# A change to a kernel

A Trainium2 kernel in Tile for eight cores. Each change is traced through the code before it is run; then its result is given, and at the end why.

## The inputs

From the reference program:

~~~python
kernel_name = 'mk_prb_d1_jaxref_r8_66ae17'
_drawn_inputs = setup_float32
def setup_float32(seed: int=0):
    np.random.seed(seed)
    _w = jnp.asarray
    def _L0_attn_setup():
        import jax, jax.numpy as jnp
        import numpy as np
        HIDDEN = 256
        HEADS = 16
        HEAD_DIM = HIDDEN // HEADS
        NEG = -10000000000.0
        key = jax.random.key(0)
        k1, k2, k3 = jax.random.split(key, 3)
        x = jax.random.normal(k1, (2, 256, HIDDEN), dtype=jnp.float32)
        w_qkv = jax.random.normal(k2, (HIDDEN, 3 * HIDDEN), dtype=jnp.float32) / np.sqrt(HIDDEN)
        w_out = jax.random.normal(k3, (HIDDEN, HIDDEN), dtype=jnp.float32) / np.sqrt(HIDDEN)
        return {'x': x, 'w_qkv': w_qkv, 'w_out': w_out}
    _L0_attn_in = _L0_attn_setup()
    def _L0_ffn_setup():
        import jax, jax.numpy as jnp
        import numpy as np
        BF16 = jnp.bfloat16
        E4M3 = jnp.float8_e4m3fn
        FEATURES = 256
        HIDDEN = 1024
        B, S = (4, 256)
        def _qdot(x, w, out_dtype=BF16):
            return jnp.dot(x.astype(E4M3), w.astype(E4M3), preferred_element_type=out_dtype)
        key = jax.random.key(0)
        k1, k2, k3 = jax.random.split(key, 3)
        x = jax.random.normal(k1, (B, S, FEATURES), dtype=BF16)
        w_gating = jax.random.normal(k2, (2, FEATURES, HIDDEN), dtype=jnp.float32) / np.sqrt(FEATURES)
        w_linear = jax.random.normal(k3, (HIDDEN, FEATURES), dtype=jnp.float32) / np.sqrt(HIDDEN)
        return {'x': x, 'w_gating': w_gating, 'w_linear': w_linear}
    _L0_ffn_in = _L0_ffn_setup()
    _d = {'L0_attn_x': _L0_attn_in['x'], 'L0_attn_w_qkv': _L0_attn_in['w_qkv'], 'L0_attn_w_out': _L0_attn_in['w_out'], 'L0_ffn_w_gating': _L0_ffn_in['w_gating'], 'L0_ffn_w_linear': _L0_ffn_in['w_linear']}
    _x0 = _d['L0_attn_x']
    _d['L0_attn_x'] = jax.random.normal(jax.random.fold_in(jax.random.key(0), 1), (16, 256, 256), dtype=_x0.dtype)
    del _x0
    return _d
def setup_float32(seed=0):
    import zlib
    import numpy as np
    out = dict(_drawn_inputs(seed))
    spreads = {}
    factors = {}
    for name, (base, spread) in spreads.items():
        noise = np.random.default_rng([zlib.crc32(name.encode()), seed]).standard_normal(out[name].shape)
        drawn = base * np.exp(spread * noise) if base else spread * noise
        out[name] = jnp.asarray(drawn.astype(out[name].dtype))
    for name, factor in factors.items():
        out[name] = (out[name] * factor).astype(out[name].dtype)
    return out
def setup_inputs():
    return {k: jnp.asarray(v).astype(jnp.bfloat16) for k, v in setup_float32(0).items()}
~~~

## The kernel

This version passes the check below.

~~~python
import contextlib
import math
from concourse import mybir
from concourse.libnrt import (
    PhysicalAddress,
    get_dma_mask_from_physical,
    logical_to_physical_core_id,
)
from concourse.masks import make_identity
ACT = mybir.ActivationFunctionType
ALU = mybir.AluOpType
ENG = mybir.EngineType
BF = mybir.dt.bfloat16
F16 = mybir.dt.float16
F32 = mybir.dt.float32
I16 = mybir.dt.int16
I32 = mybir.dt.int32
GRID = 1.5 * 2.0**30
DOWN, UP = 2.0**-8, 2.0**8
ALL8 = ("core_a", "core_b", "hbm")
def input_shard_spec():
    return {
        "L0_attn_x": (ALL8, None, None),
        "L0_ffn_w_gating": (None, None, ALL8),
        "L0_ffn_w_linear": (ALL8, None),
    }
def kernel(tc, ins, outs):
    nc = tc.nc
    x, w_qkv, w_out = ins["L0_attn_x"], ins["L0_attn_w_qkv"], ins["L0_attn_w_out"]
    w_gat, w_lin = ins["L0_ffn_w_gating"], ins["L0_ffn_w_linear"]
    out = outs[0]
    groups = [list(range(8))]
    def grid(o, i):
        nc.vector.tensor_scalar(out=o, in0=i, scalar1=GRID, scalar2=GRID, op0=ALU.add, op1=ALU.subtract)
    def scale(eng, o, i, s):
        eng.tensor_scalar(out=o, in0=i, scalar1=s, scalar2=None, op0=ALU.mult)
    with contextlib.ExitStack() as es:
        sb = es.enter_context(tc.sbuf_pool(name="sb", bufs=1))
        wk = es.enter_context(tc.sbuf_pool(name="wk", bufs=2))
        ps = es.enter_context(tc.psum_pool(name="ps", bufs=8))
        xs = [sb.tile([128, 2, 256], BF, name=f"xs{b}") for b in range(2)]
        xr = x.rearrange("b (q p) f -> p b q f", p=128)
        nc.sync.dma_start(out=xs[0][:], in_=xr[:, 0])
        nc.scalar.dma_start(out=xs[1][:], in_=xr[:, 1])
        wsh = sb.tile([128, 6, 128], BF, name="wsh")
        wgr = w_gat.rearrange("g (k p) n -> p g k n", p=128)
        wq = sb.tile([128, 2, 768], BF, name="wq")
        nc.sync.dma_start(out=wq[:], in_=w_qkv.rearrange("(k p) n -> p k n", p=128))
        nc.scalar.dma_start(out=wsh[:, 0:2, :], in_=wgr[:, 1])
        nc.sync.dma_start(out=wsh[:, 2:4, :], in_=wgr[:, 0])
        nc.sync.dma_start(out=wsh[:, 4:6, :], in_=w_lin.rearrange("p (a n) -> p a n", a=2))
        wo = sb.tile([128, 2, 256], BF, name="wo")
        nc.sync.dma_start(out=wo[:], in_=w_out.rearrange("(k p) n -> p k n", p=128))
        es.enter_context(tc.manual_schedule(engines={ENG.PE, ENG.DVE, ENG.Activation, ENG.Pool}))
        nc.scalar.preload_act_table_set("natural_log_exp_and_others")
        epst = sb.tile([128, 1], F32, name="epst")
        nc.vector.memset(epst[:], 1e-5)
        lnd = sb.tile([128, 1], F32, name="lnd")
        nc.vector.memset(lnd[:], math.log(DOWN))
        warm = sb.tile([128, 512], BF, name="warm")
        nc.vector.memset(warm[:], 0.0)
        pidx = sb.tile([128, 1], I32, name="pidx")
        nc.gpsimd.iota(pidx[:], pattern=[[0, 1]], base=0, channel_multiplier=1)
        podd = sb.tile([128, 1], I32, name="podd")
        nc.vector.tensor_scalar(out=podd[:], in0=pidx[:], scalar1=4, scalar2=1,
                                op0=ALU.logical_shift_right, op1=ALU.bitwise_and)
        ident16 = sb.tile([128, 128], F16, name="ident16")
        make_identity(nc, ident16[:])
        mh = [sb.tile([128, 1], F32, name=f"mh{i}") for i in range(2)]
        nc.vector.tensor_copy(out=mh[1][:], in_=podd[:])
        nc.vector.tensor_scalar(out=mh[0][:], in0=mh[1][:], scalar1=-1.0, scalar2=1.0, op0=ALU.mult, op1=ALU.add)
        va = [sb.tile([128, 2, 16, 18], BF, name=f"va{b}") for b in range(2)]
        for b in range(2):
            nc.gpsimd.memset(va[b][:, :, :, 16:18], DOWN)
        ident = sb.tile([128, 128], BF, name="ident")
        nc.gpsimd.tensor_copy(out=ident[:], in_=ident16[:])
        ones = sb.tile([128, 1], BF, name="ones")
        nc.vector.memset(ones[:], 1.0)
        w1 = sb.tile([128, 8, 2, 128], F16, name="w1")
        w2 = sb.tile([128, 8, 4, 128], F16, name="w2")
        land = [sb.tile([128, 8, 256], BF, name=f"land{t}") for t in range(4)]
        res = [sb.tile([128, 256], BF, name=f"res{t}") for t in range(4)]
        cc = es.enter_context(
            tc.collective(replica_groups=groups, shared_outs=[w1[:], w2[:]] + [e[:] for e in land], sems=6)
        )
        def heat(n, w=512):
            pw = ps.tile([128, 512], F32, name="pw", tag="s")
            for _ in range(n):
                nc.tensor.matmul(out=pw[:, 0:w], lhsT=warm[:, 0:128], rhs=warm[:, 0:w], start=True, stop=True)
        xh = [sb.tile([128, 2, 256], F16, name=f"xh{b}") for b in range(2)]
        xnT = [sb.tile([128, 2, 256], F16, name=f"xnT{b}") for b in range(2)]
        xq = [sb.tile([128, 2, 256], F16, name=f"xq{b}") for b in range(2)]
        qT = {(i, b, j): sb.tile([128, 256], BF, name=f"qT{i}{b}{j}") for i in range(2) for b in range(2) for j in range(2)}
        kT = {(b, j): sb.tile([128, 256], BF, name=f"kT{b}{j}") for b in range(2) for j in range(2)}
        mvs = {}
        pts = {}
        def stats(b):
            st = wk.tile([128, 2, 6], F32, name="st")
            mv = wk.tile([128, 2, 2], F32, name="mv")
            rs = wk.tile([128, 2], F32, name="rs")
            for q in range(2):
                nc.vector.bn_stats(out=st[:, q, :], in_=xs[b][:, q, :])
            mvs[b] = (st, mv, rs)
        def moments(b):
            st, mv, rs = mvs[b]
            for q in range(2):
                nc.vector.bn_aggr(out=mv[:, q, :], in_=st[:, q, :])
            nc.scalar.activation(out=rs[:], in_=mv[:, :, 1], func=ACT.Ln, bias=epst[:], scale=1.0)
            nc.scalar.activation(out=rs[:], in_=rs[:], func=ACT.Exp, scale=-0.5, bias=lnd[:])
        def norm(b):
            _, mv, rs = mvs[b]
            for q in range(2):
                nc.vector.tensor_scalar(out=xh[b][:, q, :], in0=xs[b][:, q, :], scalar1=mv[:, q, 0:1],
                                        scalar2=rs[:, q : q + 1], op0=ALU.subtract, op1=ALU.mult)
        def flip(b):
            pts[b] = ps.tile([128, 2, 256], F16, name="pt", tag="s")
            for q in range(2):
                for k in range(2):
                    nc.tensor.transpose(out=pts[b][:, k, q * 128 : (q + 1) * 128],
                                        in_=xh[b][:, q, k * 128 : (k + 1) * 128], identity=ident16[:])
        def qk(b, j, split=False):
            pqk = [ps.tile([128, 2, 256], F32, name="pqk", tag="s") for _ in range(1 + split)]
            pqk = [t[:, i, :] for i, t in zip(range(2), (pqk[0], pqk[-1]))]
            for i, c in enumerate((256, 0)):
                for k in range(2):
                    nc.tensor.matmul(out=pqk[i], lhsT=wq[:, k, c + 128 * j : c + 128 * j + 128],
                                     rhs=xnT[b][:, k, :], start=(k == 0), stop=(k == 1))
            return pqk
        def qmask(eng, i, b, j, pqk):
            if eng is nc.scalar:
                eng.activation(out=qT[i, b, j][:], in_=pqk[1], func=ACT.Copy, scale=mh[i][:])
            else:
                eng.tensor_scalar(out=qT[i, b, j][:], in0=pqk[1], scalar1=mh[i][:], scalar2=None, op0=ALU.mult)
        def kcopy(b, j, pqk):
            nc.vector.tensor_copy(out=kT[b, j][:], in_=pqk[0])
        def vproj(b):
            pv = ps.tile([128, 2, 256], F32, name="pv", tag="s")
            for u in range(2):
                for k in range(2):
                    nc.tensor.matmul(out=pv[:, u, :], lhsT=xnT[b][:, k, u * 128 : (u + 1) * 128],
                                     rhs=wq[:, k, 512:768], start=(k == 0), stop=(k == 1))
            return pv
        def vcopy(b, pv):
            nc.vector.tensor_copy(out=va[b][:, :, :, 0:16], in_=pv[:].rearrange("p u (h d) -> p u h d", h=16))
        ff1 = [sb.tile([128, 8, 256], BF, name=f"ff1{b}") for b in range(2)]
        attn = [sb.tile([128, 2, 16, 16], BF, name=f"attn{b}") for b in range(2)]
        rsum = sb.tile([128, 2, 2, 16], F32, name="rsum")
        Pt = {}
        mask = dict(compare_op=ALU.is_ge, fill=0.0, base=0, channel_multiplier=-1)
        def scores(b, d):
            P = Pt[b, d] = wk.tile([128, 4, 512], BF, name="P", bufs=6)
            s = [ps.tile([128, 512], F32, name="s", tag="s") for _ in range(4)]
            w = 256 if d < 2 else 128
            parts = [(j, h) for j in ((d,) if d < 2 else (0, 1)) for h in range(2)]
            for n, (j, h) in enumerate(parts):
                for r in range(4):
                    rr = slice(32 * r, 32 * r + 32)
                    nc.tensor.matmul(out=s[r][:, n * w : (n + 1) * w], lhsT=kT[b, j][rr, 256 - w : 384 - w],
                                     rhs=qT[h, b, j][rr, 256 - w : 256], start=True, stop=True)
            for r in range(4):
                nc.scalar.activation(out=P[:, r, :], in_=s[r][:], func=ACT.Exp, scale=0.25 * UP * UP)
                if r % 2:
                    m = P[:, r - 1 : r + 1, :].rearrange("p r (n q) -> p (r n) q", q=w)[:, :, 0:128]
                    nc.gpsimd.affine_select(out=m, in_=m, pattern=[[0, 1024 // w], [1, 128]], **mask)
        def weighted(b, j):
            O = ps.tile([128, 2, 8, 17], F32, name="O", tag="s")
            for r in range(4):
                for h in range(2):
                    g = 2 * r + h
                    hd = 8 * j + g
                    nc.tensor.matmul(out=O[:, 0, g, :], lhsT=Pt[b, j][:, r, h * 256 : h * 256 + 128],
                                     rhs=va[b][:, 0, hd, 0:17], start=True, stop=True)
                    nc.tensor.matmul(out=O[:, 1, g, :], lhsT=Pt[b, j][:, r, h * 256 + 128 : h * 256 + 256],
                                     rhs=va[b][:, 0, hd, 0:17], start=True, stop=False)
                    c = (2 * j + h) * 128
                    nc.tensor.matmul(out=O[:, 1, g, :], lhsT=Pt[b, 2][:, r, c : c + 128],
                                     rhs=va[b][:, 1, hd, 0:17], start=False, stop=True)
            rl = rsum[:, b, :, 8 * j : 8 * j + 8]
            nc.vector.reciprocal(out=rl, in_=O[:, :, :, 16])
            nc.vector.tensor_tensor(out=attn[b][:, :, 8 * j : 8 * j + 8, :], in0=O[:, :, :, 0:16],
                                    in1=rl.unsqueeze(3).broadcast_to([128, 2, 8, 16]), op=ALU.mult)
        def up(b, m2):
            pf = ps.tile([128, 2, 256], F32, name="pf", tag="s")
            for i in range(2):
                for k in range(2):
                    nc.tensor.matmul(out=pf[:, i, :], lhsT=w1[:, 2 * m2 + i, k, :], rhs=xq[b][:, k, :],
                                     start=(k == 0), stop=(k == 1))
            scale(nc.vector, ff1[b][:, 2 * m2 : 2 * m2 + 2, :], pf[:], UP)
        act = [[sb.tile([128, 4, 128], F16, name=f"act{t}{h}") for h in range(2)] for t in range(4)]
        gl = {}
        def gate(t, h):
            pf = ps.tile([128, 4, 128], F32, name="pg", tag="s")
            for i in range(4):
                for k in range(2):
                    nc.tensor.matmul(out=pf[:, i, :], lhsT=w2[:, 4 * h + i, k, :],
                                     rhs=xq[t // 2][:, k, (t % 2) * 128 : (t % 2) * 128 + 128],
                                     start=(k == 0), stop=(k == 1))
            g = gl[t, h] = wk.tile([128, 4, 128], BF, name="g", bufs=8)
            nc.scalar.activation(out=g[:], in_=pf[:], func=ACT.Gelu_apprx_tanh, scale=UP * UP)
        def glu(t):
            for h in range(2):
                nc.vector.tensor_tensor(out=act[t][h][:], in0=gl[t, h][:],
                                        in1=ff1[t // 2][:, 4 * h : 4 * h + 4, (t % 2) * 128 : (t % 2) * 128 + 128],
                                        op=ALU.mult)
            for h in range(2):
                grid(act[t][h][:].bitcast(I16), act[t][h][:].bitcast(I16))
        wos = sb.tile([128, 2, 256], BF, name="wos")
        attnT = [sb.tile([128, 2, 256], BF, name=f"attnT{b}") for b in range(2)]
        pt2 = {}
        def turn(b, evac=True):
            pt = pt2[b] = ps.tile([128, 2, 256], BF, name="pt2", tag="s")
            for k in range(2):
                for q in range(2):
                    nc.tensor.transpose(out=pt[:, k, q * 128 : (q + 1) * 128],
                                        in_=attn[b][:, q, 8 * k : 8 * k + 8, :].rearrange("p h d -> p (h d)"),
                                        identity=ident[:])
            if evac:
                turned(b)
        def turned(b):
            nc.vector.tensor_copy(out=attnT[b][:], in_=pt2[b][:])
        py = {}
        def outproj(t):
            py[t] = ps.tile([128, 256], F32, name="py", tag="s")
            for k in range(2):
                nc.tensor.matmul(out=py[t][:], lhsT=attnT[t // 2][:, k, (t % 2) * 128 : (t % 2) * 128 + 128],
                                 rhs=wos[:, k, :], start=(k == 0), stop=False)
        def down(t):
            for m in range(8):
                nc.tensor.matmul(out=py[t][:], lhsT=act[t][m // 4][:, m % 4, :],
                                 rhs=w2[:, m, 2:4, :].rearrange("p a n -> p (a n)"), start=False, stop=(m == 7))
        def finish(t):
            nc.vector.scalar_tensor_tensor(out=res[t][:], in0=py[t][:], scalar=UP * UP, in1=xs[t // 2][:, t % 2, :],
                                           op0=ALU.mult, op1=ALU.add)
        okm = sb.tile([128, 64], BF, name="okm")
        count = sb.tile([1, 1], I32, name="count")
        def check():
            r = rsum[:].rearrange("p b t h -> p (b t h)")
            scale_ok = dict(out=okm[:], in0=r)
            nc.vector.tensor_scalar(scalar1=1e-30, scalar2=None, op0=ALU.is_ge, **scale_ok)
            nc.vector.scalar_tensor_tensor(scalar=1e30, in1=okm[:], op0=ALU.is_le, op1=ALU.mult, **scale_ok)
        def tally():
            pc = ps.tile([1, 64], F32, name="pc", tag="s")
            nc.tensor.matmul(out=pc[:], lhsT=ones[:], rhs=okm[:], start=True, stop=True)
            return pc
        def tallied(pc):
            with nc.allow_low_precision(reason="a count of at most 8192 is exact"):
                nc.vector.tensor_reduce(out=count[:], in_=pc[:], axis=mybir.AxisListType.X, op=ALU.add)
        hm = sb.tile([128, 4], F32, name="hm")
        def guarded(b, j, h):
            q = wk.tile([128, 4, 256], BF, name="gq")
            nc.vector.tensor_tensor(out=q[:], in0=qT[h, b, j][:].unsqueeze(1).broadcast_to([128, 4, 256]),
                                    in1=hm[:].unsqueeze(2).broadcast_to([128, 4, 256]), op=ALU.mult)
            s = [ps.tile([128, n, 512 // n], F32, name="gs", tag="s") for n in (2, 2, 4)]
            for i in range(2):
                nc.tensor.matmul(out=s[i][:], lhsT=kT[b, j][:, 0:128], rhs=q[:, 2 * i : 2 * i + 2, :],
                                 start=True, stop=True)
            nc.tensor.matmul(out=s[2][:], lhsT=kT[b, j][:, 128:256], rhs=q[:, :, 128:256], start=True, stop=True)
            def causal(lo, hi):
                for m in (lo[:, :, 0:128], hi):
                    nc.gpsimd.affine_select(out=m, in_=m, pattern=[[0, 4], [1, 128]], compare_op=ALU.is_ge, fill=-1e30,
                                            base=0, channel_multiplier=-1)
            lo = wk.tile([128, 4, 256], F32, name="glo")
            hi = wk.tile([128, 4, 128], F32, name="ghi")
            for i in range(2):
                nc.scalar.activation(out=lo[:, 2 * i : 2 * i + 2, :], in_=s[i][:], func=ACT.Copy)
            nc.scalar.activation(out=hi[:], in_=s[2][:], func=ACT.Copy)
            causal(lo, hi[:])
            nc.vector.tensor_tensor(out=lo[:, :, 128:256], in0=lo[:, :, 128:256], in1=hi[:], op=ALU.max)
            tr = wk.tile([128, 32, 32], F32, name="gtr")
            nc.vector.transpose(out=tr[:].rearrange("p c k -> p (c k)"), in_=lo[:].rearrange("p r q -> p (r q)"))
            m1 = wk.tile([128, 32], F32, name="gm1")
            nc.vector.tensor_reduce(out=m1[:], in_=tr[:], axis=mybir.AxisListType.X, op=ALU.max)
            m4 = wk.tile([32, 4, 32], F32, name="gm4")
            for a in range(4):
                nc.vector.tensor_copy(out=m4[:, a, :], in_=m1[32 * a : 32 * a + 32, :])
            mx = wk.tile([32, 32], F32, name="gmx")
            nc.vector.tensor_reduce(out=mx[:], in_=m4[:].rearrange("p a c -> p c a"), axis=mybir.AxisListType.X,
                                    op=ALU.max)
            mb = wk.tile([32, 32, 32], F32, name="gmb")
            nc.vector.tensor_copy(out=mb[:], in_=mx[:].unsqueeze(2).broadcast_to([32, 32, 32]))
            mt = wk.tile([128, 4, 256], F32, name="gmt")
            nc.vector.transpose(out=mt[0:32].rearrange("p r q -> p (r q)"), in_=mb[:].rearrange("p c k -> p (c k)"))
            for a in range(1, 4):
                nc.vector.tensor_copy(out=mt[32 * a : 32 * a + 32], in_=mt[0:32])
            dl = wk.tile([128, 4, 256], F32, name="gdl")
            dh = wk.tile([128, 4, 128], F32, name="gdh")
            for i in range(2):
                nc.vector.tensor_tensor(out=dl[:, 2 * i : 2 * i + 2, :], in0=s[i][:], in1=mt[:, 2 * i : 2 * i + 2, :],
                                        op=ALU.subtract)
            nc.vector.tensor_tensor(out=dh[:], in0=s[2][:], in1=mt[:, :, 128:256], op=ALU.subtract)
            causal(dl, dh[:])
            pl = wk.tile([128, 4, 256], BF, name="gpl")
            ph = wk.tile([128, 4, 128], BF, name="gph")
            nc.scalar.activation(out=pl[:], in_=dl[:], func=ACT.Exp, scale=0.25 * UP * UP)
            nc.scalar.activation(out=ph[:], in_=dh[:], func=ACT.Exp, scale=0.25 * UP * UP)
            O = ps.tile([128, 2, 4, 17], F32, name="go", tag="s")
            for r in range(4):
                hd = 8 * j + 2 * r + h
                for u in range(2):
                    nc.tensor.matmul(out=O[:, u, r, :], lhsT=pl[:, r, u * 128 : (u + 1) * 128],
                                     rhs=va[b][:, 0, hd, 0:17], start=True, stop=u == 0)
                nc.tensor.matmul(out=O[:, 1, r, :], lhsT=ph[:, r, :], rhs=va[b][:, 1, hd, 0:17],
                                 start=False, stop=True)
            rl = wk.tile([128, 2, 4], F32, name="grl")
            nc.vector.reciprocal(out=rl[:], in_=O[:, :, :, 16])
            nc.vector.tensor_tensor(
                out=attn[b][:, :, 8 * j : 8 * j + 8, :].rearrange("p u (r h) d -> p u r h d", h=2)[:, :, :, h, :],
                in0=O[:, :, :, 0:16], in1=rl[:].unsqueeze(3).broadcast_to([128, 2, 4, 16]), op=ALU.mult)
        wh = [sb.tile([128, n, 128], F16, name=f"wh{i}") for i, n in enumerate((2, 4))]
        def share(i, w):
            grid(wh[i][:].bitcast(I16), wh[i][:].bitcast(I16))
            cc.remote_dma_broadcast_einops(w[:], wh[i][:], remote_sem=cc.sems[i], repeat="R p a n -> S p R a n")
        heat(8)
        stats(0)
        moments(0)
        stats(1)
        moments(1)
        norm(0)
        flip(0)
        heat(2)
        norm(1)
        for i in range(2):
            nc.scalar.activation(out=wh[i][:], in_=wsh[:, 2 * i : 2 + 4 * i, :], func=ACT.Copy, scale=DOWN)
        nc.vector.tensor_copy(out=xnT[0][:], in_=pts[0][:])
        p00 = qk(0, 0, split=True)
        share(0, w1)
        flip(1)
        p01 = qk(0, 1)
        kcopy(0, 0, p00)
        qmask(nc.scalar, 0, 0, 0, p00)
        qmask(nc.scalar, 1, 0, 0, p00)
        nc.vector.tensor_copy(out=xnT[1][:], in_=pts[1][:])
        share(1, w2)
        cc.wait_inc(cc.sems[0], 16, acquire=[w1[:]])
        cc.wait_inc(cc.sems[1], 16, acquire=[w2[:]])
        scores(0, 0)
        p10 = qk(1, 0)
        heat(1)
        kcopy(0, 1, p01)
        qmask(nc.vector, 0, 0, 1, p01)
        qmask(nc.vector, 1, 0, 1, p01)
        scores(0, 2)
        grid(xq[0][:].bitcast(I16), xnT[0][:].bitcast(I16))
        kcopy(1, 0, p10)
        qmask(nc.vector, 0, 1, 0, p10)
        qmask(nc.vector, 1, 1, 0, p10)
        up(0, 0)
        pv0 = vproj(0)
        up(0, 1)
        scores(0, 1)
        vcopy(0, pv0)
        p11 = qk(1, 1)
        pv1 = vproj(1)
        kcopy(1, 1, p11)
        qmask(nc.vector, 0, 1, 1, p11)
        qmask(nc.vector, 1, 1, 1, p11)
        grid(xq[1][:].bitcast(I16), xnT[1][:].bitcast(I16))
        vcopy(1, pv1)
        scores(1, 0)
        up(0, 2)
        up(0, 3)
        weighted(0, 0)
        scores(1, 2)
        up(1, 0)
        weighted(0, 1)
        scale(nc.vector, wos[:], wo[:], DOWN * DOWN)
        up(1, 1)
        scores(1, 1)
        turn(0)
        up(1, 2)
        up(1, 3)
        gate(0, 0)
        gate(0, 1)
        weighted(1, 0)
        gate(1, 0)
        gate(1, 1)
        glu(0)
        weighted(1, 1)
        gate(2, 0)
        gate(2, 1)
        check()
        outproj(0)
        pc = tally()
        down(0)
        glu(1)
        tallied(pc)
        finish(0)
        gate(3, 0)
        gate(3, 1)
        safe = nc.values_load(count[0:1, 0:1], engines=(ENG.Pool, ENG.Activation, ENG.PE, ENG.DVE),
                              min_val=0, max_val=8192)
        with tc.If(safe < 8192, preferred_fallthrough_block=True):
            nc.vector.tensor_reduce(out=hm[:], in_=ident[:].rearrange("p (r d) -> p r d", r=4),
                                    axis=mybir.AxisListType.X, op=ALU.add)
            for b in range(2):
                for j in range(2):
                    for h in range(2):
                        guarded(b, j, h)
            turn(0)
            outproj(0)
            down(0)
            finish(0)
        turn(1, evac=False)
        outproj(1)
        down(1)
        glu(2)
        turned(1)
        outproj(2)
        down(2)
        glu(3)
        finish(1)
        outproj(3)
        finish(2)
        down(3)
        finish(3)
        outr = out.rearrange("(r b) (q p) f -> p r (b q) f", r=8, p=128)
        for arm in tc.SwitchCoreId([ENG.Pool, ENG.SP]):
            rank = arm.logical % 8
            root = logical_to_physical_core_id(arm.logical - rank, arm.node_id_4)
            if rank:
                pa = PhysicalAddress.from_phys(root, node_id=arm.node_id_4)
                dm = get_dma_mask_from_physical(arm.pa.phys, root)
                for t in range(4):
                    cc.remote_dma(land[t][:, rank, :], res[t][:], remote_sem=cc.sems[2 + t],
                                  pid=pa.pnc, routing_id=pa.rid, dma_engine_mask=dm)
            else:
                cc.wait_entry_barrier(synchronizes=[land[0][:]])
                n = 0
                for r in range(1, 8):
                    src = logical_to_physical_core_id(arm.logical + r, arm.node_id_4)
                    n += get_dma_mask_from_physical(src, root).bit_count()
                for t in range(4):
                    nc.sync.dma_start(out=outr[:, 0, t, :], in_=res[t][:])
                    cc.wait_inc(cc.sems[2 + t], n, acquire=[land[t][:]])
                    nc.sync.dma_start(out=outr[:, 1:8, t, :], in_=land[t][:, 1:8, :])
~~~

## The check

Each version is built for the chip and then run in the instruction-level simulator with its race detector on. The run must end, and the outputs must be finite and agree with the reference within bounds. A version can fail by a data race, a semaphore race, a deadlock, NaN or inf, wrong values, a read of memory that it has not written, or a refusal by the build. The simulator fills memory that was never written with NaN and refuses most reads of bytes that still belong to an earlier tile. Tile gives a tile its slot at its first write; tiles of one tag take their slots in the order in which the code first writes them, while other ready work may be reordered; a deadlock over slots is found when the kernel is built.

## Change 1, to the kernel above

~~~diff
--- before.py
+++ after.py
@@ -17,6 +17,7 @@
 I32 = mybir.dt.int32
 GRID = 1.5 * 2.0**30
 DOWN, UP = 2.0**-8, 2.0**8
+SHIFT, LIM = 60.0, 6.0625 * DOWN
 ALL8 = ("core_a", "core_b", "hbm")
 def input_shard_spec():
     return {
@@ -67,8 +68,15 @@
         ident16 = sb.tile([128, 128], F16, name="ident16")
         make_identity(nc, ident16[:])
         mh = [sb.tile([128, 1], F32, name=f"mh{i}") for i in range(2)]
+        hi = [sb.tile([128, 1], F32, name=f"hi{i}") for i in range(2)]
+        lo = [sb.tile([128, 1], F32, name=f"lo{i}") for i in range(2)]
         nc.vector.tensor_copy(out=mh[1][:], in_=podd[:])
-        nc.vector.tensor_scalar(out=mh[0][:], in0=mh[1][:], scalar1=-1.0, scalar2=1.0, op0=ALU.mult, op1=ALU.add)
+        nc.vector.tensor_scalar(out=mh[0][:], in0=podd[:], scalar1=-1.0, scalar2=1.0, op0=ALU.mult, op1=ALU.add)
+        for i in range(2):
+            scale(nc.vector, hi[i][:], mh[i][:], LIM)
+            scale(nc.vector, lo[i][:], mh[i][:], -LIM)
+        shift = sb.tile([128, 1], F32, name="shift")
+        nc.vector.memset(shift[:], -SHIFT)
         va = [sb.tile([128, 2, 16, 18], BF, name=f"va{b}") for b in range(2)]
         for b in range(2):
             nc.gpsimd.memset(va[b][:, :, :, 16:18], DOWN)
@@ -91,7 +99,8 @@
         xnT = [sb.tile([128, 2, 256], F16, name=f"xnT{b}") for b in range(2)]
         xq = [sb.tile([128, 2, 256], F16, name=f"xq{b}") for b in range(2)]
         qT = {(i, b, j): sb.tile([128, 256], BF, name=f"qT{i}{b}{j}") for i in range(2) for b in range(2) for j in range(2)}
-        kT = {(b, j): sb.tile([128, 256], BF, name=f"kT{b}{j}") for b in range(2) for j in range(2)}
+        kq = {(b, j): sb.tile([128, 2, 256], BF, name=f"kq{b}{j}") for b in range(2) for j in range(2)}
+        kT = {bj: t[:, 0, :] for bj, t in kq.items()}
         mvs = {}
         pts = {}
         def stats(b):
@@ -126,13 +135,17 @@
                     nc.tensor.matmul(out=pqk[i], lhsT=wq[:, k, c + 128 * j : c + 128 * j + 128],
                                      rhs=xnT[b][:, k, :], start=(k == 0), stop=(k == 1))
             return pqk
-        def qmask(eng, i, b, j, pqk):
-            if eng is nc.scalar:
-                eng.activation(out=qT[i, b, j][:], in_=pqk[1], func=ACT.Copy, scale=mh[i][:])
-            else:
-                eng.tensor_scalar(out=qT[i, b, j][:], in0=pqk[1], scalar1=mh[i][:], scalar2=None, op0=ALU.mult)
+        def qmask(i, b, j, pqk):
+            nc.vector.tensor_scalar(out=qT[i, b, j][:], in0=pqk[1], scalar1=hi[i][:], scalar2=lo[i][:],
+                                    op0=ALU.min, op1=ALU.max)
         def kcopy(b, j, pqk):
-            nc.vector.tensor_copy(out=kT[b, j][:], in_=pqk[0])
+            nc.vector.tensor_scalar(out=kT[b, j], in0=pqk[0], scalar1=LIM, scalar2=-LIM, op0=ALU.min, op1=ALU.max)
+        top = sb.tile([128, 4], F32, name="top")
+        def merge(b, j):
+            nc.gpsimd.tensor_tensor(out=kq[b, j][:, 1, :], in0=qT[0, b, j][:], in1=qT[1, b, j][:], op=ALU.add)
+        def watch(b, j):
+            nc.vector.tensor_reduce(out=top[:, 2 * b + j : 2 * b + j + 1], in_=kq[b, j][:], axis=mybir.AxisListType.XY,
+                                    op=ALU.max, apply_absolute_value=True)
         def vproj(b):
             pv = ps.tile([128, 2, 256], F32, name="pv", tag="s")
             for u in range(2):
@@ -158,7 +171,7 @@
                     nc.tensor.matmul(out=s[r][:, n * w : (n + 1) * w], lhsT=kT[b, j][rr, 256 - w : 384 - w],
                                      rhs=qT[h, b, j][rr, 256 - w : 256], start=True, stop=True)
             for r in range(4):
-                nc.scalar.activation(out=P[:, r, :], in_=s[r][:], func=ACT.Exp, scale=0.25 * UP * UP)
+                nc.scalar.activation(out=P[:, r, :], in_=s[r][:], func=ACT.Exp, scale=0.25 * UP * UP, bias=shift[:])
                 if r % 2:
                     m = P[:, r - 1 : r + 1, :].rearrange("p r (n q) -> p (r n) q", q=w)[:, :, 0:128]
                     nc.gpsimd.affine_select(out=m, in_=m, pattern=[[0, 1024 // w], [1, 128]], **mask)
@@ -231,21 +244,36 @@
         def finish(t):
             nc.vector.scalar_tensor_tensor(out=res[t][:], in0=py[t][:], scalar=UP * UP, in1=xs[t // 2][:, t % 2, :],
                                            op0=ALU.mult, op1=ALU.add)
-        okm = sb.tile([128, 64], BF, name="okm")
+        okm = sb.tile([128, 68], BF, name="okm")
         count = sb.tile([1, 1], I32, name="count")
+        def watched():
+            nc.vector.tensor_scalar(out=okm[:, 64:68], in0=top[:], scalar1=LIM, scalar2=None, op0=ALU.is_lt)
         def check():
-            r = rsum[:].rearrange("p b t h -> p (b t h)")
-            scale_ok = dict(out=okm[:], in0=r)
-            nc.vector.tensor_scalar(scalar1=1e-30, scalar2=None, op0=ALU.is_ge, **scale_ok)
-            nc.vector.scalar_tensor_tensor(scalar=1e30, in1=okm[:], op0=ALU.is_le, op1=ALU.mult, **scale_ok)
+            nc.vector.tensor_scalar(out=okm[:, 0:64], in0=rsum[:].rearrange("p b t h -> p (b t h)"), scalar1=1e32 * UP,
+                                    scalar2=None, op0=ALU.is_le)
         def tally():
-            pc = ps.tile([1, 64], F32, name="pc", tag="s")
+            pc = ps.tile([1, 68], F32, name="pc", tag="s")
             nc.tensor.matmul(out=pc[:], lhsT=ones[:], rhs=okm[:], start=True, stop=True)
             return pc
         def tallied(pc):
-            with nc.allow_low_precision(reason="a count of at most 8192 is exact"):
+            with nc.allow_low_precision(reason="a count of at most 8704 is exact"):
                 nc.vector.tensor_reduce(out=count[:], in_=pc[:], axis=mybir.AxisListType.X, op=ALU.add)
         hm = sb.tile([128, 4], F32, name="hm")
+        def exact():
+            xb = wk.tile([128, 2, 512], F16, name="gx", bufs=1)
+            for b in range(2):
+                nc.vector.tensor_copy(out=xb[:, :, 256 * b : 256 * b + 256], in_=xnT[b][:])
+            for j in range(2):
+                p = [ps.tile([128, 512], F32, name="gp", tag="s") for _ in range(2)]
+                for i, c in enumerate((256, 0)):
+                    for k in range(2):
+                        nc.tensor.matmul(out=p[i][:], lhsT=wq[:, k, c + 128 * j : c + 128 * j + 128],
+                                         rhs=xb[:, k, :], start=(k == 0), stop=(k == 1))
+                for b in range(2):
+                    nc.vector.tensor_copy(out=kT[b, j], in_=p[0][:, 256 * b : 256 * b + 256])
+                    for i in range(2):
+                        nc.vector.tensor_scalar(out=qT[i, b, j][:], in0=p[1][:, 256 * b : 256 * b + 256],
+                                                scalar1=mh[i][:], scalar2=None, op0=ALU.mult)
         def guarded(b, j, h):
             q = wk.tile([128, 4, 256], BF, name="gq")
             nc.vector.tensor_tensor(out=q[:], in0=qT[h, b, j][:].unsqueeze(1).broadcast_to([128, 4, 256]),
@@ -327,9 +355,9 @@
         flip(1)
         p01 = qk(0, 1)
         kcopy(0, 0, p00)
-        qmask(nc.scalar, 0, 0, 0, p00)
-        qmask(nc.scalar, 1, 0, 0, p00)
-        nc.vector.tensor_copy(out=xnT[1][:], in_=pts[1][:])
+        qmask(0, 0, 0, p00)
+        qmask(1, 0, 0, p00)
+        nc.scalar.copy(out=xnT[1][:], in_=pts[1][:])
         share(1, w2)
         cc.wait_inc(cc.sems[0], 16, acquire=[w1[:]])
         cc.wait_inc(cc.sems[1], 16, acquire=[w2[:]])
@@ -337,30 +365,35 @@
         p10 = qk(1, 0)
         heat(1)
         kcopy(0, 1, p01)
-        qmask(nc.vector, 0, 0, 1, p01)
-        qmask(nc.vector, 1, 0, 1, p01)
+        qmask(0, 0, 1, p01)
+        qmask(1, 0, 1, p01)
         scores(0, 2)
         grid(xq[0][:].bitcast(I16), xnT[0][:].bitcast(I16))
         kcopy(1, 0, p10)
-        qmask(nc.vector, 0, 1, 0, p10)
-        qmask(nc.vector, 1, 1, 0, p10)
+        qmask(0, 1, 0, p10)
+        qmask(1, 1, 0, p10)
         up(0, 0)
         pv0 = vproj(0)
         up(0, 1)
+        watch(0, 0)
+        merge(0, 0)
         scores(0, 1)
+        merge(0, 1)
         vcopy(0, pv0)
         p11 = qk(1, 1)
         pv1 = vproj(1)
         kcopy(1, 1, p11)
-        qmask(nc.vector, 0, 1, 1, p11)
-        qmask(nc.vector, 1, 1, 1, p11)
+        qmask(0, 1, 1, p11)
+        qmask(1, 1, 1, p11)
         grid(xq[1][:].bitcast(I16), xnT[1][:].bitcast(I16))
         vcopy(1, pv1)
         scores(1, 0)
+        merge(1, 0)
         up(0, 2)
         up(0, 3)
         weighted(0, 0)
         scores(1, 2)
+        merge(1, 1)
         up(1, 0)
         weighted(0, 1)
         scale(nc.vector, wos[:], wo[:], DOWN * DOWN)
@@ -369,6 +402,10 @@
         turn(0)
         up(1, 2)
         up(1, 3)
+        watch(0, 1)
+        watch(1, 0)
+        watch(1, 1)
+        watched()
         gate(0, 0)
         gate(0, 1)
         weighted(1, 0)
@@ -388,10 +425,11 @@
         gate(3, 0)
         gate(3, 1)
         safe = nc.values_load(count[0:1, 0:1], engines=(ENG.Pool, ENG.Activation, ENG.PE, ENG.DVE),
-                              min_val=0, max_val=8192)
-        with tc.If(safe < 8192, preferred_fallthrough_block=True):
+                              min_val=0, max_val=8704)
+        with tc.If(safe < 8704, preferred_fallthrough_block=True):
             nc.vector.tensor_reduce(out=hm[:], in_=ident[:].rearrange("p (r d) -> p r d", r=4),
                                     axis=mybir.AxisListType.X, op=ALU.add)
+            exact()
             for b in range(2):
                 for j in range(2):
                     for h in range(2):
~~~

### Trace

1. The diff, hunk by hunk.
 - Constants: SHIFT = 60.0 and LIM = 6.0625·2^-8.
 - Setup: `hi[i]`, `lo[i]` and `shift`, each [128, 1] F32 in `sb`. `mh[0]` now comes from `podd`.
 - `kT` tiles become `kq[b, j]`, [128, 2, 256] BF, and `kT[b, j]` is the AP `t[:, 0, :]`.
 - `qmask` and `kcopy` become min/max clamps on VectorE. `top` [128, 4], `merge` (Pool) and `watch` (VectorE) are new.
 - The Exp in `scores` gains `bias=shift[:]`.
 - `okm` goes to [128, 68] and `pc` to [1, 68]; `check` is one compare; `watched` fills columns 64:68.
 - `exact` is new inside the `If`, using tags "gx" and "s".
 - Main sequence: new `qmask` calls, `xnT[1]` evacuated by ScalarE, four `merge`, four `watch` and one `watched` placed.
 - The limit is 8704 instead of 8192.

2. Setup. `podd` is I32, written by `tensor_scalar` before `mh[0]` reads it. An odd 16-row group gives podd = 1, so mh[1] = 1 and mh[0] = 0. `hi[i]` is LIM or 0, and `lo[i]` is -LIM or -0. `scale(nc.vector, hi[i][:], mh[i][:], LIM)` runs after both `mh` writes. `shift` is memset before any `scores`. Every new setup name has its writer first.

3. Name clash: do `hi` and `lo` in `guarded` disturb `qmask`? `guarded` assigns `lo = wk.tile(...)` and `hi = wk.tile(...)` in its own function scope, and `causal(lo, hi)` takes them as parameters. `qmask` sees the outer lists.

4. The clamp. For i with mask 1, min(q, LIM) then max(-LIM) clamps. For mask 0, min(q, 0) then max(·, 0) gives 0, which is the masking wanted. `pqk[1]` is the only PSUM tensor input, and the pointer scalars are both F32, as the Trainium skill's Vector page asks when two share an instruction. 6.0625 = 97/16 is exact in BF, so a clamped value equals LIM and `is_lt` sees it.

5. The shift. Clamped logits are at most 16·6.0625²/4 = 147, so exp(147 − 60) = e^87 ≈ 6e37, below the FP32 and BF maxima. Ordinary rows give about e^-60 ≈ 9e-27, times DOWN about 3e-29, with reciprocal near 3e28. `check` admits up to 1e32·256 = 2.6e34. The quotient is unchanged by the shift, since the denominator column of `va` holds DOWN and shares the factor. No fault in the ordinary range.

6. Count. `okm` has 64 + 4 = 68 columns × 128 rows = 8704, matching `safe < 8704`. `check` writes 0:64 and `watched` writes 64:68, both before `tally`. `pc` at [1, 68] F32 is 272 bytes, one bank.

7. `kq` halves: who writes each? Half 0 is written by `kcopy`, through `out=kT[b, j]`. Half 1 has one writer only: `merge`, with `out=kq[b, j][:, 1, :]`. `exact` writes only half 0 and `qT`. `watch(b, j)` has `in_=kq[b, j][:]`, all 512 elements of each partition, both halves.

8. Question: does each `merge` precede its `watch`? The main sequence is walked in order.
 - (0, 0): after `up(0, 1)` come `watch(0, 0)` and, on the next line, `merge(0, 0)`. The reduce is issued first.
 - (0, 1): `merge(0, 1)` follows `scores(0, 1)`; `watch(0, 1)` comes after `up(1, 3)`. Good.
 - (1, 0): `merge(1, 0)` follows `scores(1, 0)`; its watch is late. Good.
 - (1, 1): `merge(1, 1)` follows `scores(1, 2)`; its watch is late. Good.
So only the pair (0, 0) is reversed.

9. Following (0, 0). `kcopy(0, 0, p00)` writes `kq00[:, 0, :]`, 256 BF elements, which gives the tile its slot. At `watch(0, 0)` no instruction has named `kq00[:, 1, :]`. Tile takes dependencies from the order of the code, so `watch` depends on `kcopy` alone, and `merge(0, 0)` is ordered after `watch` as a write after a read. Pool cannot run ahead of it: the dependency points the other way. So on every schedule the reduce reads 256 elements per partition that nothing has written. The tile is allocated once and these calls stand in no loop, so no earlier iteration left data there.

10. What then follows? Those bytes are filled with NaN. If the read were let through, `top[:, 0]` could be NaN, `is_lt` would give 0, and the count would fall below 8704, entering the `If`; `exact` and `guarded` recompute attention there. The final output might then be finite. That does not undo the read itself, which the check names as a failure. Whether a max drops NaN, the Trainium skill does not say; the unwritten read is certain either way.

11. Remaining places. In `exact`, "gp" has two [128, 512] F32 tiles, one bank each, in the shared tag of 8; `xb` is written in both halves, 0:256 and 256:512, before the matmuls; each 512-column output fills one bank and its group opens with `start=(k == 0)`. `kT[b, j]` without `[:]` is an AP, as `out=` needs, and `kT[b, j][rr, ...]` slices it. The matmuls in `scores(0, 0)` use `kT` and `qT` only, so they do not touch half 1.

12. More neighbours. `merge` on Pool reads and writes SBUF only, so the rule that GpSimd cannot touch PSUM holds. Its inputs `qT[0, b, j]` and `qT[1, b, j]` are written by `qmask` before each merge. `nc.scalar.copy` of `pts[1]` reads F16 PSUM and writes F16 SBUF, legal for ScalarE. `top` columns 0..3 are all written by the four watches before `watched` reads them. SBUF growth is about 4·512 bytes for `kq`, 2 KiB for "gx" and small tiles; the sum is skipped.

13. Weighing. One fault is certain: `watch(0, 0)` reads `kq00[:, 1, :]` before `merge(0, 0)` writes it. No race accompanies it, since Tile orders the pair, only in the wrong direction. NaN on the way is the consequence, met after the read. The forecast is a failure by a read of never-written memory.

Verdict before the run: it reads memory that it has not written, or goes out of bounds (chance of passing: 5 in 100).

### Result

The version read memory that it had not written, or went out of bounds.

~~~text
concourse.bass_interp.WorkerFailure: Worker process crashed during simulation: 1 (exit code 1), 2 (exit code 1), 3 (exit code 1), 4 (exit code 1), 5 (exit code 1), 6 (exit code 1), 7 (exit code 1), 8 (exit code 1)
Worker 1 raised RuntimeError: Attempt to read data for sbuf tensor kq00_182 (id: 52) accessed memory that's partially uninitialized
(The other workers' errors are in this exception's `raised`, and on stderr.)
~~~

## Trying a fix

Step 9 found it: `kq00_182` is the tile `kq[0, 0]`, and "partially uninitialized" is its half 1, read by `watch(0, 0)` before `merge(0, 0)` writes it; all 8 workers run this code. The repair exchanges the two calls. The other three pairs already stand in order.

~~~diff
--- before.py
+++ after.py
@@ -376,6 +376,6 @@
         pv0 = vproj(0)
         up(0, 1)
+        merge(0, 0)
         watch(0, 0)
-        merge(0, 0)
         scores(0, 1)
         merge(0, 1)
~~~

With `merge(0, 0)` first, both halves of `kq[0, 0]` are written and Tile makes the reduce wait for Pool. VectorE now waits behind Pool's masks of `scores(0, 0)` and `scores(0, 2)`, whose inputs all come from earlier calls, so no cycle forms. No space is added. A second fault may still lie behind the crash, in the shifted Exp, the count or `exact`; none shows in the code, so the risk is small. Chance of passing: 90 in 100.

The patched version passed the check.

The pass confirms that the order of the two calls was the fault; it does not show that the `If` ran, and the patched version was not run on a chip. The patch cures it: the reduce now depends on both writers. VectorE gives up its independence of Pool at that point. Moving `watch(0, 0)` beside `watch(0, 1)`, after `up(1, 3)`, would also serve, with `merge(0, 0)` left where it was.

## Why change 1 failed

The deciding rule is the check's: no read of bytes that the kernel has not written. Tile keeps the order in which the code writes conflicting accesses, so a reader placed before a writer is never held for it. Before the change `kT[b, j]` was a whole tile with one writer, `kcopy`, and no instruction read a second half.

A chip, not run, would reduce whatever the bytes held. By the code, large leftovers would send it needlessly into the `If`. Small ones would hide a clamped query in batch 0, `j` = 0 from `watch` and could let the clamped scores through, unless the row-sum compare in `check` or another `watch` caught them, so the guard itself is broken.

The trace in hindsight. Step 8 decided it; step 7 prepared it with the single writer of half 1, and step 9 gave the direction in which Tile orders the pair. Step 10 left open whether a max drops NaN; the failing run stopped at the read, so that stays unsettled. No second fault was named, and none appeared. The clamps, the shift, the count of 8704 and the legality of `merge` on Pool agree with the patched version's pass; `exact` sits inside the `If`, and nothing printed shows that it ran.

To carry over. When a tile gains a second part with its own writer and a reader spans the whole tile, check for every index pair that each part's writer stands before that reader in the code, since Tile keeps that order instead of mending it.
